# A change to a kernel

A Trainium2 kernel in raw Bass. Each change is traced through the code before it is run; then its result is given, and at the end why.

## The inputs

From the reference program:

~~~python
kernel_name = 'mk_audio_tower_d1_tok_audfeat256_r4_b17c08'
~~~

The reference program's inputs, by name, type and shape:

~~~text
x: float32 [32, 750, 64]
L0_tok_A_log: float32 [3, 64, 64]
L0_tok_D: float32 [3, 64]
L0_tok_W_dbc: float32 [3, 129, 64]
L0_tok_W_dt: float32 [3, 64, 1]
L0_tok_b_dt: float32 [3, 64]
L0_attn_Wqkv: float32 [192, 64]
L0_attn_bqkv: float32 [192]
L0_attn_Wproj: float32 [64, 64]
L0_attn_bproj: float32 [64]
L0_attn_temperature: float32 [1, 8, 1, 1]
L0_ffn_gate_w: float32 [64, 16]
L0_ffn_gate_b: float32 [16]
L0_ffn_w1: float32 [16, 64, 128]
L0_ffn_w2: float32 [16, 64, 128]
L0_ffn_w3: float32 [16, 128, 64]
~~~

## The kernel

This version passes the check below. Parts that the changes do not touch are left out, as marked.

~~~python
from contextlib import ExitStack
import concourse.bass as bass
from concourse import mybir
ALU = mybir.AluOpType
ACT = mybir.ActivationFunctionType
AXX = mybir.AxisListType.X
AXXY = mybir.AxisListType.XY
F32 = mybir.dt.float32
F32R = mybir.dt.float32r
BF16 = mybir.dt.bfloat16
I32 = mybir.dt.int32
BATCH, SEQ, C = 32, 750, 64
GROUPS, NB = 2, 8
NS = 64
LAYERS = 3
# ... lines 16 to 21 left out
TP = 94
TOK = 2 * TP
QC = 2 * TOK
# ... lines 25 to 29 left out
NE, HID = 16, 128
# ... lines 31 to 35 left out
FT, FTN = 120, 3
# ... lines 37 to 41 left out
PHASES = [(0, 0, 4), (0, 3000, 4), (0, 6000, 4), (0, 9000, 4), (1, 0, 4), (1, 3000, 4), (2, 0, 2), (2, 1496, 2)]
WIDTH = [750, 750, 748]
NP = len(PHASES)
UB = [sum(u for _, _, u in PHASES[:p]) for p in range(NP + 1)]
UNITS = UB[NP]
PH = [p for p in range(NP) for _ in range(PHASES[p][2])]
STATIC = 2
# ... lines 49 to 62 stand in the diff
    SCALE = float(D) ** 0.25
    with ExitStack() as ctx:
        def sb(name, shape, dt=F32):
            return ctx.enter_context(nc.sbuf_tensor(name, shape, dt))
        def sem(name):
            return ctx.enter_context(nc.semaphore(name))
        pairs = [ctx.enter_context(nc.psum_tensor(f"pair{i}", [128, 1024], F32)) for i in range(4)]
        bank = [pairs[i // 2][:, 512 * (i % 2):512 * (i % 2) + 512] for i in range(8)]
        big = sb("big", [128, 24000])
        with nc.sbuf_tensor("spread", [128, 4500], F32) as spread, nc.sbuf_tensor("work", [128, 8400], F32) as work:
# ... lines 73 to 81 left out
        ident, blocks, tri, slotno, temp, w0, bdt, dskip, wdt, A = (
# ... lines 83 to 90 left out
        w0pm = sb("w0pm", [128, LAYERS, 32])
# ... lines 92 to 107 left out
        smx = sb("smx", [128, 1])
# ... lines 109 to 112 left out
        fast = sb("fast", [64, 1])
        slow = sb("slow", [64, 1])
        rank = sb("rank", [64, 1])
        onehot = sb("onehot", [64, NS])
# ... lines 117 to 122 left out
        dA = two(0, 750)
        hC = [two(1500, 750), two(6000, 750, work)]
        PT, R, W = (work[:, 750 * i:750 * i + 750] for i in range(3))
        E = two(2250, 750, work)
        y0T = [work[:, at:at + 750] for at in (3750, 4500, 5250)]
# ... lines 128 to 132 left out
        St = two(3000, 750, spread)
        rowsd = nc.dram_tensor("rowsd", (2, 6, 750), F32, kind="Internal").ap()
        wdtc = sb("wdtc", [128, LAYERS])
        minus1 = sb("minus1", [128, 1])
        gsel = [sb(f"gsel{k}", [128, 128]) for k in range(2)]
        def pick(at, rows, n, count=2):
# ... lines 139 to 167 left out
        rw_p, mx_p, s_p, b_p, pl_p = sem("rw_p"), sem("mx_p"), sem("s_p"), sem("b_p"), sem("pl_p")
        abs_a, relu_a, exp_a, log_a, one_a = sem("abs_a"), sem("relu_a"), sem("exp_a"), sem("log_a"), sem("one_a")
        dk_a, sel_a, rw_a, sm_a = sem("dk_a"), sem("sel_a"), sem("rw_a"), sem("sm_a")
        p_v, t_v, y_v = sem("p_v"), sem("t_v"), sem("y_v")
        bu_v, sc_v, hc_v = sem("bu_v"), sem("sc_v"), sem("hc_v")
        sum_g, cor_g, dl_g, u_g = sem("sum_g"), sem("cor_g"), sem("dl_g"), sem("u_g")
        yp_g, xa_g = sem("yp_g"), sem("xa_g")
        rw_d = sem("rw_d")
        c_d, s_d = ([sem(f"{k}_d{i}") for i in range(2)] for k in "cs")
        dec_v, dec_p, dec_a = sem("dec_v"), sem("dec_p"), sem("dec_a")
        more_p, more_a, more_v, more_g = sem("more_p"), sem("more_a"), sem("more_v"), sem("more_g")
# ... lines 179 to 208 left out
        later += [(t[:, :], a[n]) for t, n in (
            (bqkv, "bqkv"), (bproj, "bproj"), (gateb, "gate_b"), (floor, "floor"), (ridx, "ridx"),
            (centering, "centering"), (averaging, "averaging"))]
# ... lines 212 to 218 stand in the diff
        NRV, NRA, GTN = 5, 3, 14
        FF = NE * 2
        PERIODS = NQ + 4
# ... lines 222 to 230 left out
        def xcols(l, c, w):
            return big[:, X_AT[l] + c:X_AT[l] + c + w]
        def unit(n):
            p = PH[n]
            l, c, _ = PHASES[p]
            return p, l, WIDTH[l], xcols(l, c + (n - UB[p]) * WIDTH[l], WIDTH[l])
        def of(t, n):
            at = 750 * (n % RING)
            return t[:, at:at + WIDTH[PHASES[PH[n]][0]]]
        def pooled(n):
            p, q = PH[n], n - UB[PH[n]]
            l, c, _ = PHASES[p]
            if l == 0:
                return xcols(1, (c // 750 + q) * 375, 375)
            if l == 1:
                return xcols(2, (c // 750 + q) * 374, 374).rearrange("p (b t) -> p b t", b=2)
            at = (c // 748 + q) * 4 * TOK
            return resid[:, at:at + 4 * TOK].rearrange("p (b t) -> p b t", b=4)[:, :, 0:NT]
        def source(p, n):
            if PHASES[p][0] == 1:
                return (p - 4) * 2 + (n - UB[p]) // 2, 2 * (n - UB[4]) + 1
            return p - 2, UB[p - 2] + 2 * (n - UB[p]) + 1
        def chain(n):
            p = PH[n] if n >= 0 else -1
# ... lines 255 to 262 stand in the diff
            if value > 0:
                eng.wait_ge(sem, value)
        def halves(t, l):
            if l == 0:
                s = t[:, 0:750].rearrange("p (t k) -> p t k", k=2)
                return s[:, :, 0], s[:, :, 1]
            s = t[:, 0:750].rearrange("p (b t) -> p b t", b=2)[:, :, 0:374].rearrange("p b (t k) -> p b t k", k=2)
            return s[:, :, :, 0], s[:, :, :, 1]
        def parts(t, l):
            return t[:, 0:375] if l == 0 else t[:, 0:374].rearrange("p (b t) -> p b t", b=2)
        def seqs(t, l):
            return t[:, 0:WIDTH[l]].rearrange("p (b t) -> p b t", t=LEN[l])
        def wait_alone(eng, sem, value):
            eng.wait_ge(sem, value)
            eng.sem_inc(waited, 1)
        block = ctx.enter_context(nc.Block())
        @block.sync
        def _(sp):
            def load(i):
                lo, hi = X_PARTS[i]
                g, at = divmod(lo, NB * SEQ)
# ... lines 284 to 290 stand in the diff
                sp.wait_ge(rw_a, k + 1)
                if k > 1:
# ... lines 293 to 311 stand in the diff
                        sp.dma_start(Ct[c_of % 2][64 * b:64 * b + 64, :, 0:w],
                                     rowsd[i:i + 1, 2 * b:2 * b + 2, 0:w].to_broadcast([64, STATIC, w]))\
                            .then_inc(c_d[c_of % 2], 16)
            load(0)
            sp.wait_ge(params_in, PARAMS)
# ... lines 317 to 366 left out
        def _(pe):
            pe.sem_inc(more_p, 1)
            def wide(dst, lhsT, rhs, w):
                pe.matmul(dst[:, 0:512], lhsT, rhs[:, 0:512], start=True, stop=True)
                return pe.matmul(dst[:, 512:w], lhsT, rhs[:, 512:w], start=True, stop=True)
            def x_ready(n):
                p, l, _, _ = unit(n)
                if l:
                    src_p, src_n = source(p, n)
                    pe.wait_ge(xa_g, src_n + 1)
                    pe.wait_ge(more_g, MG[src_p + 1])
                elif p == 0:
# ... lines 379 to 387 stand in the diff
                    for c in range(2):
                        mm = pe.matmul(bank[0][32 * c:32 * c + 32, 0:w // 2], rowsel[p % 2][:, :],
                                       x[:, w // 2 * c:w // 2 * c + w // 2], start=True, stop=True)
                if s_of is not None:
                    _, l, w, x = unit(s_of)
                    x_ready(s_of)
                    for c in range(2):
                        mm = pe.matmul(bank[0][64 + 32 * c:96 + 32 * c, 0:w // 2], w0pm[:, l, :],
                                       x[:, w // 2 * c:w // 2 * c + w // 2], start=True, stop=True)
                mm.then_inc(rw_p, 1)
            def mixed(n):
                p, _, w, x = unit(n)
                pe.wait_ge(dec_v, p * DECV + 8)
                after(pe, y_v, n)
                wide(pairs[3], mT2[p % 2][:, :], x, w).then_inc(mx_p, 1)
            def summed(n):
                _, _, w, _ = unit(n)
                pe.wait_ge(p_v, n + 1)
                wide(pairs[3], blocks, PT, w).then_inc(s_p, 1)
            def weighted_b(n, j):
                p, _, w, x = unit(n)
                pe.wait_ge(sel_a, p + 1)
                after(pe, hc_v, STATIC * (n - 1) + j + 1)
# ... lines 411 to 441 stand in the diff
            def extremes_spread(p):
                pe.wait_ge(dec_v, p * DECV + 2)
                pe.matmul(bank[0][:, 128:130], wdtr[0:1, PHASES[p][0], :], sext[0:1, :], start=True, stop=True)\
                    .then_inc(dec_p, 1)
            def bounds_transposed(p):
                pe.wait_ge(dec_a, p * DECA + 5)
                pe.transpose(bank[0][0:64, 256:384], amax2[:, :], ident[:, :]).then_inc(dec_p, 1)
            def ranks_and_quadratic(p):
                l = PHASES[p][0]
                pe.wait_ge(dec_v, p * DECV + 6)
                pe.matmul(bank[0][:, 400:401], tri[0:64, :], slow[:, :], start=True, stop=True)
                pe.matmul(bank[0][0:1, 402:403], slow[:, :], ones64[:, :], start=True, stop=True).then_inc(dec_p, 1)
                pe.wait_ge(dec_a, p * DECA + 6)
# ... lines 455 to 461 stand in the diff
            def more_slots(p):
                _, _, U = PHASES[p]
                last = UB[p + 1] - 1
                m = pe.value_load(count[0:1, p:p + 1], min_val=0, max_val=NS)
                with pe.If(m > STATIC):
                    pe.wait_ge(hc_v, STATIC * (last + 1))
                    pe.wait_ge(rw_a, EVENT_AT[last + 1])
                    pe.wait_ge(sm_a, TAKEN[last])
                    with pe.Fori(0, MORE) as i:
                        wait_alone(pe, more_a, i * (U + 1) + (MA[p] + 1))
                        for q in range(U):
# ... lines 473 to 535 stand in the diff
                pe.wait_ge(gt_v, r * GTN + GTN)
                if r + 1 < NQ:
                    pe.wait_ge(lg_v, r + 2)
                after(pe, dt_a, r)
                for t in range(4):
                    mm = pe.transpose(dispatchT(r)[:, TP * t:TP * t + TP],
# ... lines 542 to 716 left out
            for l in range(LAYERS):
                pe.matmul(bank[2][0:64, 128 * l:128 * l + 128].rearrange("p (k c) -> p k c", k=2), wtok[:, l, 1:65],
                          ident[0:64, 0:64].unsqueeze(1).to_broadcast([64, 2, 64]), start=True, stop=True)
                mm = pe.matmul(bank[3][0:64, 128 * l:128 * l + 128].rearrange("p (k c) -> p k c", k=2),
# ... lines 721 to 724 left out
            for l in range(LAYERS):
                mm = pe.matmul(bank[4][:, l:l + 1], wdtr[0:1, l, :], ident[0:1, 0:1], start=True, stop=True)
# ... lines 727 to 734 left out
        def _(act):
            act.sem_inc(more_a, 1)
            def softplus(n, part):
                _, l, w, _ = unit(n)
                z, d, e = St[n % 2][:, 0:w], of(delta, n), E[n % 2][:, 0:w]
                if part == 0:
                    act.wait_ge(s_d[n % 2], 32 * (n // 2 + 1))
                    after(act, dl_g, n - 1)
                    act.activation(e, z, ACT.Abs, bias=bdt[:, l:l + 1], scale=wdtc[:, l:l + 1]).then_inc(abs_a, 1)
# ... lines 744 to 754 stand in the diff
                    act.activation(W[:, 0:w], W[:, 0:w], ACT.Identity, bias=minus1[:, :]).then_inc(one_a, 1)
            def decay(n, j):
                p, l, w, _ = unit(n)
                act.wait_ge(dl_g, n + 1)
                after(act, sc_v, STATIC * (n - 1) + j + 1)
                act.wait_ge(dec_v, p * DECV + DECV)
                if j == 1 and n == UB[p] and p:
                    act.wait_ge(more_v, MV[p])
                if n == UB[p] and (p == 0 or PHASES[p - 1][0] != l):
                    act.activation(seqs(dA[j], l)[:, :, 0:1], zero[:, 0:w // LEN[l]].unsqueeze(2), ACT.Copy)
                act.activation(seqs(dA[j], l)[:, :, 1:], seqs(of(delta, n), l)[:, :, 1:], ACT.Exp,
                               scale=picked[p % 2][:, j:j + 1]).then_inc(dk_a, 1)
            def bounds(p):
                l = PHASES[p][0]
                act.wait_ge(dec_v, p * DECV + 3)
                act.activation(dn[:, :], nz[:, :], ACT.Abs, bias=bdt[:, l:l + 1], scale=-1.0).then_inc(dec_a, 1)
                act.wait_ge(dec_a, p * DECA + 1)
                act.activation(de[:, :], dn[:, :], ACT.Exp, scale=-1.0).then_inc(dec_a, 1)
                act.wait_ge(dec_a, p * DECA + 2)
                act.activation(dL[:, :], de[:, :], ACT.Ln, bias=1.0).then_inc(dec_a, 1)
                act.activation(rz[:, :], nz[:, :], ACT.Relu, bias=bdt[:, l:l + 1], scale=-1.0).then_inc(dec_a, 1)
            def exponents(p):
                act.wait_ge(dec_v, p * DECV + 4)
                act.activation(amax2[:, :], A[:, PHASES[p][0], :], ACT.Copy, scale=dmin[:, :]).then_inc(dec_a, 1)
# ... lines 779 to 784 stand in the diff
                    act.activation(sel[p % 2][j], blocks, ACT.Copy, scale=picked[p % 2][:, NS + j:NS + j + 1])
                for b in range(2):
                    blk = slice(64 * b, 64 * b + 64)
                    ins = act.activation(rowsel[p % 2][blk, 2 * b:2 * b + 2],
                                         picked[p % 2][blk, 2 * NS:2 * NS + STATIC], ACT.Copy)
                ins.then_inc(sel_a, 1)
# ... lines 791 to 807 stand in the diff
                m = act.value_load(count[0:1, p:p + 1], min_val=0, max_val=NS)
                with act.If(m > STATIC):
                    act.wait_ge(sc_v, STATIC * (last + 1))
                    with act.Fori(0, MORE) as i:
                        wait_alone(act, more_v, i * (3 * U) + MV[p])
                        for k in range(2):
                            ins = act.activation(gsel[k][:, :], blocks, ACT.Copy,
                                                 scale=picked[p % 2][:, bass.ds(i + (NS * (k + 1) + STATIC), 1)])
                        ins.then_inc(more_a, 1)
                        for q in range(U):
                            wait_alone(act, more_v, i * (3 * U) + (MV[p] + 3 * q))
                            act.activation(seqs(dA[1], l)[:, :, 1:], seqs(of(delta, UB[p] + q), l)[:, :, 1:], ACT.Exp,
                                           scale=picked[p % 2][:, bass.ds(i + STATIC, 1)]).then_inc(more_a, 1)
                with act.Else():
                    act.sem_inc(more_a, MORE * (U + 1))
# ... lines 823 to 867 stand in the diff
                after(act, dw_d[r % 2], 16 * (r // 2))
                act.activation(dT[r % 2][0:2 * NE, :], dispatchT(r), ACT.Copy).then_inc(dt_a, 1)
            def attention():
# ... lines 871 to 884 left out
                def second_deviation(r):
                    dst = xs[:, QC * r:QC * r + QC]
# ... lines 887 to 981 left out
        def _(v):
# ... lines 983 to 1014 left out
            def bc(t, m):
                return t.unsqueeze(len(t.shape)).to_broadcast(list(t.shape) + [m])
            def over(t, m, at):
                shape = list(t.shape)
                shape.insert(at, m)
                return t.unsqueeze(at).to_broadcast(shape)
# ... lines 1021 to 1059 stand in the diff
                v.wait_ge(mx_p, n + 1)
                after(v, s_p, n)
                v.tensor_tensor(PT[:, 0:w], pairs[3][:, 0:w], x, ALU.mult).then_inc(p_v, 1)
            def by_delta(n):
                _, _, w, _ = unit(n)
                v.wait_ge(s_p, n + 1)
                v.wait_ge(dl_g, n + 1)
                v.tensor_tensor(pairs[3][:, 0:w], pairs[3][:, 0:w], of(delta, n), ALU.mult).then_inc(t_v, 1)
            def output(n):
                _, l, w, x = unit(n)
                v.wait_ge(t_v, n + 1)
                after(v, xa_g, n - 2)
                v.scalar_tensor_tensor(y0T[n % 3][:, 0:w], pairs[3][:, 0:w], dskip[:, l:l + 1], x, ALU.add, ALU.mult)\
                    .then_inc(y_v, 1)
            def load(n, j):
                _, _, w, _ = unit(n)
                bu = pairs[1 + j][:, 0:w]
# ... lines 1077 to 1079 left out
            def recur(n, j):
                _, l, w, _ = unit(n)
                h = pairs[1 + j][:, 0:w]
                v.wait_ge(dk_a, STATIC * n + j + 1)
                v.wait_ge(bu_v, STATIC * n + j + 1)
                v.tensor_tensor_scan(h, dA[j][:, 0:w], h, 0.0, ALU.mult, ALU.add).then_inc(sc_v, 1)
            def read(n, j):
# ... lines 1087 to 1098 stand in the diff
                last = UB[p + 1] - 1
                m = v.value_load(count[0:1, p:p + 1], min_val=0, max_val=NS)
                with v.If(m > STATIC):
                    v.wait_ge(xa_g, last + 1)
# ... lines 1103 to 1141 stand in the diff
                if q == 0:
                    extremes(p)
                elif q == 1:
# ... lines 1145 to 1156 stand in the diff
                    lowest(s)
                    smallest_delta(s)
# ... lines 1159 to 1164 stand in the diff
                step = [0]
                l, x, d = lg[r % 2], ex[r % 2], dispatch[r % 2]
                first, m2, den = (small[:, k, :] for k in range(1, 4))
# ... lines 1168 to 1304 left out
                def add(j):
                    lo, hi = CHUNKS[j]
                    v.wait_ge(down_p, NE * (j + 1))
                    v.tensor_tensor(resid[:, lo:hi], resid[:, lo:hi], bank[4][:, 0:hi - lo], ALU.add).then_inc(add_v, 1)
# ... lines 1309 to 1326 left out
        def _(pool):
            pool.sem_inc(more_g, 1)
            def softplus(n):
                _, _, w, _ = unit(n)
                d, e = of(delta, n), E[n % 2][:, 0:w]
                pool.wait_ge(log_a, n + 1)
                pool.wait_ge(relu_a, n + 1)
                pool.tensor_tensor(d, d, R[:, 0:w], ALU.add).then_inc(sum_g, 1)
                pool.wait_ge(one_a, 2 * n + 2)
                pool.tensor_tensor(e, e, W[:, 0:w], ALU.subtract).then_inc(cor_g, 1)
                pool.wait_ge(cor_g, n + 1)
                pool.tensor_tensor(d, d, e, ALU.add).then_inc(dl_g, 1)
            def inputs(n):
# ... lines 1340 to 1345 stand in the diff
                if l < 2:
                    even, odd = halves(y0T[n % 3], l)
                    after(pool, xa_g, n)
                    pool.tensor_tensor(parts(pT, l), even, odd, ALU.add).then_inc(yp_g, 1)
                    pool.wait_ge(yp_g, n + 1)
# ... lines 1351 to 1358 stand in the diff
                m = pool.value_load(count[0:1, p:p + 1], min_val=0, max_val=NS)
                with pool.If(m > STATIC):
                    pool.wait_ge(xa_g, last + 1)
                    with pool.Fori(0, MORE) as i:
                        for q in range(U):
                            x = pooled(UB[p] + q)
                            wait_alone(pool, more_v, i * (3 * U) + (MV[p] + 3 * q + 3))
                            wait_alone(pool, more_g, i * (2 * U) + (MG[p] + 2 * q))
                            if l < 2:
                                even, odd = halves(hC[last % 2][1], l)
                                pool.tensor_tensor(parts(pT, l), even, odd, ALU.add).then_inc(more_g, 1)
                                wait_alone(pool, more_g, i * (2 * U) + (MG[p] + 2 * q + 1))
                                pool.tensor_tensor(x, x, parts(pT, l), ALU.add).then_inc(more_g, 1)
                            else:
                                pool.tensor_tensor(x, x, seqs(hC[last % 2][1], l), ALU.add).then_inc(more_g, 2)
                with pool.Else():
# ... lines 1375 to 1387 stand in the diff
                for t in qkv:
                    pool.memset(t[:, :, 64:72], 1.0)
                    ins = pool.memset(t[:, :, 136:144], 1.0)
# ... lines 1391 to 1417 left out
            pool.memset(zero[:, :], 0.0)
            pool.memset(fscale[:, 8:16], SCALE).then_inc(zeroed, 1)
# ... lines 1420 to 1426 stand in the diff
def products(eng, dst, t):
    at = 0
    for k in range(D):
        m = D - k
        ins = eng.tensor_tensor(dst[:, :, at:at + H * m].rearrange("p u (h d) -> p u h d", d=m),
                                t[:, :, :, 0:m], t[:, :, :, k:D], ALU.mult)
        at += H * m
    return ins
def shape_constants():
    import numpy as np
    f = np.float32
    half = np.arange(128) // 64
# ... lines 1439 to 1442 left out
    row = 0
# ... lines 1444 to 1461 left out
        "slotno": np.tile(np.arange(NS, dtype=f), (128, 1)), "ridx": np.tile(np.arange(NE, 0, -1, dtype=f), (128, 1)),
# ... lines 1463 to 1471 left out
    def rows(x, n=128):
        return np.tile(x.reshape(1, -1), (n, 1))
# ... lines 1474 to 1506 left out
~~~

## The check

Each version is built for the chip and then run in the instruction-level simulator with its race detector on. The run must end, and the outputs must be finite and agree with the reference within bounds. A version can fail by a data race, a semaphore race, a deadlock, NaN or inf, wrong values, a read of memory that it has not written, or a refusal by the build. The simulator fills memory that was never written with NaN and refuses most reads of bytes that still belong to an earlier tile. The race detector takes semaphore waits and drains, with what follows from them, as order. Queue order serves between TensorE's matmuls and transposes, except in the row-tile case below; on another engine it does not order a compute instruction's write after an earlier compute instruction's read, whatever the distance. It also counts as data races, when nothing orders them, two engines on one PSUM bank and 32-partition quadrant, reads included; two matmuls from different row tiles of one tiling mode into one bank and quadrant; and two Pool instructions in which different Q7 cores both read or both write the same 16 partitions, the cores being counted from each operand's start partition. A wait on an engine's compute instruction covers its earlier compute instructions. Most reads of SBUF or PSUM bytes last written under another tensor's name are refused, padding included.

## Change 1, to the kernel above

~~~diff
--- before.py
+++ after.py
@@ -49,14 +49,15 @@
 MORE = NS - STATIC
 RING = 7
 X_AT = [1500, 0, 9000]
-TAKES = [2 if PHASES[p][0] == 2 else 1 for p in PH]
+TAKES = [0 if PHASES[p][0] == 2 else 1 for p in PH]
 TAKEN = [sum(TAKES[:n + 1]) for n in range(UNITS)]
-LATE_Z = UB[NP - 1] - 2
+LAST = UB[NP - 1]
+Z_OF = UNITS
 ROWS = {-2: [(None, 0), (None, 1)]}
 for _n in range(-1, UNITS - 1):
-    ROWS[_n] = [(_n + 1, _n + 3 if _n + 3 < UB[NP - 1] else None)]
-    if _n == LATE_Z:
-        ROWS[_n] = [(_n + 1, UB[NP - 1]), (None, UB[NP - 1] + 1)]
+    ROWS[_n] = [(_n + 1, _n + 3 if _n + 3 < LAST else None)]
+    if _n == LAST - 2:
+        ROWS[_n].append((Z_OF + LAST, LAST + 1))
 EVENTS = [e for _n in sorted(ROWS) for e in ROWS[_n]]
 EVENT_AT = {_n: sum(len(ROWS[m]) for m in ROWS if m < _n) for _n in range(-2, UNITS + 1)}
 def program(nc, a, out):
@@ -212,7 +213,8 @@
         later += [(featw[:, :, :], a["featw"]), (w3[:, :, :], a["w3"])]
         PARAMS, LATER = 16 * len(first), 16 * len(later)
         X_PARTS = [(0, 750), (750, 1500), (1500, 2250), (2250, 3000), (3000, 6000), (6000, 9000), (9000, 12000)]
-        DECV, DECP, DECA = 10, 7, 6
+        DECV, DECP, DECA = 9, 7, 8
+        DP = [p * DECP - (p == NP - 1) for p in range(NP)]
         SLOT_UNITS = [MORE * n for n in UB]
         MP, MV, MG = ([1 + k * n for n in SLOT_UNITS] for k in (2, 3, 2))
         MA = [1 + MORE * (UB[p] + p) for p in range(NP + 1)]
@@ -255,8 +257,10 @@
             if n < 0 or p + 1 >= NP or PHASES[p][2] != 4:
                 return None, None
             return p + 1, n - UB[p]
+        def brief(n):
+            return n - (LAST - 2) if n in (LAST - 2, LAST - 1) else None
         def straight(n):
-            return next((p for p in (0, NP - 1) if UB[p] == n + 2), None)
+            return 0 if n == -2 else None
         def last_of(n):
             return PH[n] if n >= 0 and n + 1 == UB[PH[n] + 1] else None
         def after(eng, sem, value):
@@ -284,7 +288,9 @@
                 sp.dma_start(big[:, X_AT[0] + lo:X_AT[0] + hi], a["x"][:, g, at:at + hi - lo]).then_inc(x_in[i], 16)
             def landed(k):
                 for m, sems in zip(EVENTS[k], (c_d, s_d)):
-                    if m is not None:
+                    if m is not None and m >= Z_OF:
+                        sp.wait_ge(s_d[m % 2], 32 * ((m - Z_OF) // 2 + 1))
+                    elif m is not None:
                         sp.wait_ge(sems[m % 2], 32 * (m // 2 + 1))
             def spread_rows(k):
                 i, written = k % 2, 16 * sum(2 for e in EVENTS[:k + 1] for m in e if m is not None)
@@ -293,19 +299,20 @@
                     landed(k - 2)
                 for m, row, at, count in zip(EVENTS[k], (0, 4), (0, 64), (4, 2)):
                     if m is not None:
-                        half = unit(m)[2] // 2
+                        half = unit(m % Z_OF)[2] // 2
                         for c in range(2):
                             sp.dma_start(rowsd[i, row:row + count, half * c:half * c + half],
                                          rowsT[i][at + 32 * c:at + 32 * c + count, 0:half]).then_inc(rw_d, 16)
                 sp.wait_ge(rw_d, written)
                 c_of, s_of = EVENTS[k]
-                if s_of is not None:
-                    after(sp, relu_a, s_of - 1)
-                    for b in range(2):
-                        sp.dma_start(St[s_of % 2][64 * b:64 * b + 64, 0:unit(s_of)[2]],
-                                     rowsd[i, 4 + b:5 + b, 0:unit(s_of)[2]].to_broadcast([64, unit(s_of)[2]]))\
-                            .then_inc(s_d[s_of % 2], 16)
-                if c_of is not None:
+                for m, row in ((c_of - Z_OF if c_of is not None and c_of >= Z_OF else None, 0), (s_of, 4)):
+                    if m is not None:
+                        w = unit(m)[2]
+                        after(sp, relu_a, m - 1)
+                        for b in range(2):
+                            sp.dma_start(St[m % 2][64 * b:64 * b + 64, 0:w],
+                                         rowsd[i, row + b:row + b + 1, 0:w].to_broadcast([64, w])).then_inc(s_d[m % 2], 16)
+                if c_of is not None and c_of < Z_OF:
                     w = unit(c_of)[2]
                     after(sp, hc_v, STATIC * (c_of - 1))
                     for b in range(2):
@@ -379,9 +386,21 @@
                     pe.wait_ge(x_in[n], 16)
                 elif n == UB[p]:
                     pe.wait_ge(x_in[3 + p], 16)
+            def extreme_rows(p, dst):
+                l, c, U = PHASES[p]
+                w = WIDTH[l] // 2
+                for n in range(UB[p], UB[p + 1]):
+                    x_ready(n)
+                for i in range(2 * U):
+                    mm = pe.matmul(dst[32 * (i % 4):32 * (i % 4) + 32, 512 * (i // 4):512 * (i // 4) + w],
+                                   w0pm[:, l, :], xcols(l, c + i * w, w), start=True, stop=True)
+                return mm
             def rows(k):
                 c_of, s_of = EVENTS[k]
                 after(pe, rw_a, k)
+                if c_of is not None and c_of >= Z_OF:
+                    extreme_rows(NP - 1, bank[0]).then_inc(rw_p, 1)
+                    return
                 if c_of is not None:
                     p, _, w, x = unit(c_of)
                     pe.wait_ge(sel_a, p + 1)
@@ -411,31 +430,16 @@
                 wide(pairs[1 + j], sel[p % 2][j], x, w).then_inc(b_p, 1)
             def sums(n, part):
                 _, l, _, _ = unit(n)
-                if l < 2:
-                    if part == 0:
-                        after(pe, sm_a, TAKEN[n] - 1)
-                    pe.wait_ge(hc_v, STATIC * n + part + 1)
-                    for k, t in enumerate(halves(hC[n % 2][part], l)):
-                        mm = pe.matmul(parts(bank[1], l), ident, t, start=(part == 0 and k == 0),
-                                       stop=(part == 1 and k == 1))
-                    if part == 1:
-                        mm.then_inc(pl_p, 1)
-                else:
-                    after(pe, sm_a, TAKEN[n] - 2 + part)
-                    pe.wait_ge(hc_v, STATIC * (n + 1))
-                    for i, t in enumerate(hC[n % 2]):
-                        mm = pe.matmul(bank[1][:, 0:374], ident, t[:, 374 * part:374 * part + 374],
-                                       start=(i == 0), stop=(i == 1))
+                if l == 2:
+                    return
+                if part == 0:
+                    after(pe, sm_a, TAKEN[n] - 1)
+                pe.wait_ge(hc_v, STATIC * n + part + 1)
+                for k, t in enumerate(halves(hC[n % 2][part], l)):
+                    mm = pe.matmul(parts(bank[1], l), ident, t, start=(part == 0 and k == 0),
+                                   stop=(part == 1 and k == 1))
+                if part == 1:
                     mm.then_inc(pl_p, 1)
-            def extreme_rows(p):
-                l, c, U = PHASES[p]
-                w = WIDTH[l] // 2
-                for n in range(UB[p], UB[p + 1]):
-                    x_ready(n)
-                for i in range(2 * U):
-                    mm = pe.matmul(pairs[1][32 * (i % 4):32 * (i % 4) + 32, 512 * (i // 4):512 * (i // 4) + w],
-                                   w0pm[:, l, :], xcols(l, c + i * w, w), start=True, stop=True)
-                mm.then_inc(dec_p, 1)
             def extremes_row(p):
                 pe.wait_ge(dec_v, p * DECV + 1)
                 pe.matmul(bank[0][0:1, 0:128], smx[:, :], ident[:, :], start=True, stop=True).then_inc(dec_p, 1)
@@ -455,7 +459,7 @@
                 pe.matmul(bank[0][:, 0:128], wBTf[:, :], wCT[:, l, :], start=True, stop=True).then_inc(dec_p, 1)
             def picks(p):
                 l = PHASES[p][0]
-                pe.wait_ge(dec_v, p * DECV + 9)
+                pe.wait_ge(dec_a, p * DECA + 8)
                 for i, t in enumerate((AT, wBT, wCT)):
                     mm = pe.matmul(bank[0][:, NS * i:NS * i + NS], t[:, l, :], onehot[:, :], start=True, stop=True)
                 mm.then_inc(dec_p, 1)
@@ -473,63 +477,79 @@
                             _, _, w, x = unit(UB[p] + q)
                             wait_alone(pe, more_v, i * (3 * U) + (MV[p] + 3 * q))
                             wide(pairs[0], gsel[0][:, :], x, w).then_inc(more_p, 1)
-                            wide(pairs[2], gsel[1][:, :], x, w).then_inc(more_p, 1)
+                            wait_alone(pe, more_v, i * (3 * U) + (MV[p] + 3 * q + 2))
+                            wide(pairs[0], gsel[1][:, :], x, w).then_inc(more_p, 1)
                 with pe.Else():
                     pe.sem_inc(more_p, 2 * MORE * U)
                 pe.nop()
             def period(n):
                 here, nxt = n >= 0, 0 <= n + 1 < UNITS
                 p, q = chain(n)
+                k = brief(n)
                 s = straight(n)
-                old = n - 1 if n > 0 and last_of(n - 1) is None else None
-                if n > 0 and last_of(n - 1) is not None:
+                new = n > 0 and last_of(n - 1) is not None
+                old = n - 1 if n > 0 and not new else None
+                if new:
                     pe.wait_ge(more_v, MV[last_of(n - 1) + 1])
+                    summed(n + 1)
                 if q == 1:
                     extremes_spread(p)
-                if here:
+                elif k == 1:
+                    extremes_spread(NP - 1)
+                if here and not new:
                     weighted_b(n, 1)
+                if k == 1:
+                    bounds_transposed(NP - 1)
+                    ranks_and_quadratic(NP - 1)
+                    mixed(n + 1)
+                    picks(NP - 1)
                 if q in (1, 2):
                     pe.wait_ge(dec_v, p * DECV + (3, 8)[q - 1])
-                for k in range(EVENT_AT[n], EVENT_AT[n + 1]):
-                    rows(k)
+                for e in range(EVENT_AT[n], EVENT_AT[n + 1]):
+                    rows(e)
                 if old is not None:
                     sums(old, 0)
-                if nxt:
+                if k == 1:
+                    weighted_b(n + 1, 0)
+                if nxt and not new:
                     summed(n + 1)
-                if q is not None:
-                    pe.wait_ge(rw_a, EVENT_AT[n + 1])
                 if q == 0:
                     pe.wait_ge(hc_v, STATIC * n + 1)
-                    extreme_rows(p)
+                    extreme_rows(p, pairs[1]).then_inc(dec_p, 1)
+                    pe.wait_ge(rw_a, EVENT_AT[n + 1])
                 elif q == 1:
+                    pe.wait_ge(rw_a, EVENT_AT[n + 1])
                     bounds_transposed(p)
                 elif q == 2:
+                    pe.wait_ge(rw_a, EVENT_AT[n + 1])
                     picks(p)
                 if s is not None:
                     pe.wait_ge(rw_a, EVENT_AT[n + 1])
-                    after(pe, hc_v, STATIC * n + 1)
-                    extreme_rows(s)
+                    extreme_rows(s, pairs[1]).then_inc(dec_p, 1)
                     extremes_row(s)
                     extremes_spread(s)
                     bounds_transposed(s)
                     ranks_and_quadratic(s)
                     picks(s)
                     pe.wait_ge(dec_v, s * DECV + DECV)
-                if nxt and q != 0:
+                if nxt and q != 0 and k != 1:
                     weighted_b(n + 1, 0)
                 if old is not None:
                     sums(old, 1)
                 if q == 0:
-                    pe.wait_ge(dec_v, p * DECV + 1)
+                    extremes_row(p)
                     weighted_b(n + 1, 0)
-                if n + 2 < UNITS:
-                    mixed(n + 2)
-                if q == 0:
-                    extremes_row(p)
                 elif q == 1:
                     ranks_and_quadratic(p)
+                if k == 0:
+                    extremes_row(NP - 1)
+                elif n + 2 < UNITS:
+                    if last_of(n) is not None:
+                        sums(n, 0)
+                    mixed(n + 2)
                 if last_of(n) is not None:
-                    sums(n, 0)
+                    if nxt:
+                        weighted_b(n + 1, 1)
                     sums(n, 1)
                     more_slots(last_of(n))
             def dispatch_transposed(r):
@@ -744,11 +764,12 @@
                     after(act, sum_g, n)
                     act.activation(R[:, 0:w], z, ACT.Relu, bias=bdt[:, l:l + 1], scale=wdtc[:, l:l + 1])\
                         .then_inc(relu_a, 1)
-                else:
+                elif part == 1:
                     act.wait_ge(abs_a, n + 1)
                     act.activation(e, e, ACT.Exp, scale=-1.0).then_inc(exp_a, 1)
                     act.wait_ge(exp_a, n + 1)
                     act.activation(d, e, ACT.Ln, bias=1.0).then_inc(log_a, 1)
+                else:
                     after(act, cor_g, n)
                     act.activation(W[:, 0:w], e, ACT.Identity, bias=1.0).then_inc(one_a, 1)
                     act.wait_ge(one_a, 2 * n + 1)
@@ -779,6 +800,11 @@
             def fast_weights(p):
                 act.wait_ge(dec_v, p * DECV + 6)
                 act.activation(wBTf[:, :], wBT[:, PHASES[p][0], :], ACT.Copy, scale=fast[:, :]).then_inc(dec_a, 1)
+            def onehot_of(p):
+                act.wait_ge(dec_v, p * DECV + 7)
+                act.activation(onehot[:, :], slotno[0:64, :], ACT.Abs, bias=rank[:, :], scale=-1.0).then_inc(dec_a, 1)
+                act.wait_ge(dec_a, p * DECA + 7)
+                act.activation(onehot[:, :], onehot[:, :], ACT.Relu, bias=1.0, scale=-1.0).then_inc(dec_a, 1)
             def spread_weights(p):
                 act.wait_ge(dec_v, p * DECV + DECV)
                 for j in range(STATIC):
@@ -791,17 +817,16 @@
             def rows_out(k):
                 c_of, s_of = EVENTS[k]
                 at, to = 0 if c_of is not None else 64, 128 if s_of is not None else 64
-                half = max(unit(m)[2] for m in EVENTS[k] if m is not None) // 2
+                half = max(unit(m % Z_OF)[2] for m in EVENTS[k] if m is not None) // 2
                 act.wait_ge(rw_p, k + 1)
                 after(act, rw_d, 16 * sum(2 for e in EVENTS[:max(k - 1, 0)] for m in e if m is not None))
                 act.activation(rowsT[k % 2][at:to, 0:half], bank[0][at:to, 0:half], ACT.Copy).then_inc(rw_a, 1)
-            def sums_out(n, part):
-                p, l, _, _ = unit(n)
-                act.wait_ge(pl_p, TAKEN[n] - TAKES[n] + part + 1)
-                dst = pooled(n)
+            def sums_out(n):
+                _, l, _, _ = unit(n)
                 if l == 2:
-                    dst = dst[:, 2 * part:2 * part + 2, :]
-                act.activation(dst, parts(bank[1], min(l, 1)), ACT.Copy).then_inc(sm_a, 1)
+                    return
+                act.wait_ge(pl_p, TAKEN[n])
+                act.activation(pooled(n), parts(bank[1], l), ACT.Copy).then_inc(sm_a, 1)
             def more_slots(p):
                 l, _, U = PHASES[p]
                 last = UB[p + 1] - 1
@@ -823,45 +848,57 @@
                 act.nop()
             def period(n):
                 p, q = chain(n)
+                k = brief(n)
                 s = straight(n)
                 old = n - 1 if n > 0 and last_of(n - 1) is None else None
                 nxt = 0 <= n + 1 < UNITS
+                if k == 1:
+                    softplus(n + 1, 0)
+                    bounds(NP - 1)
                 if n >= 0:
                     decay(n, 1)
                 if q == 1:
                     bounds(p)
-                for k in range(EVENT_AT[n], EVENT_AT[n + 1]):
-                    rows_out(k)
+                elif q == 2:
+                    onehot_of(p)
+                if k == 1:
+                    exponents(NP - 1)
+                    softplus(n + 1, 1)
+                    fast_weights(NP - 1)
+                    softplus(n + 1, 2)
+                    onehot_of(NP - 1)
+                    spread_weights(NP - 1)
+                for e in range(EVENT_AT[n], EVENT_AT[n + 1]):
+                    rows_out(e)
                 if s is not None:
+                    softplus(n + 2, 0)
                     bounds(s)
-                    if s == 0:
-                        softplus(n + 2, 0)
                     exponents(s)
-                    if nxt:
+                    softplus(n + 2, 1)
+                    fast_weights(s)
+                    softplus(n + 2, 2)
+                    onehot_of(s)
+                    spread_weights(s)
+                if n == -1:
+                    decay(n + 1, 0)
+                if n + 2 < UNITS and s is None and k != 0:
+                    softplus(n + 2, 0)
+                    if q == 1:
+                        exponents(p)
+                    if k == 1:
                         decay(n + 1, 0)
-                    fast_weights(s)
-                    if s == 0:
-                        softplus(n + 2, 1)
-                    spread_weights(s)
-                if n + 2 < UNITS and s != 0:
-                    softplus(n + 2, 0)
-                if q == 1:
-                    exponents(p)
-                if n + 2 < UNITS and s != 0:
                     softplus(n + 2, 1)
-                if old is not None:
-                    sums_out(old, 0)
-                if nxt and s is None:
-                    decay(n + 1, 0)
-                if old is not None and TAKES[old] == 2:
-                    sums_out(old, 1)
+                    softplus(n + 2, 2)
                 if q == 1:
                     fast_weights(p)
-                elif q == 2:
+                if old is not None:
+                    sums_out(old)
+                if nxt and n >= 0 and k != 1:
+                    decay(n + 1, 0)
+                if q == 2:
                     spread_weights(p)
                 if last_of(n) is not None:
-                    for part in range(TAKES[n]):
-                        sums_out(n, part)
+                    sums_out(n)
                     more_slots(last_of(n))
             def dispatch_transposed(r):
                 act.wait_ge(dt_p, r + 1)
@@ -1021,39 +1058,37 @@
             def extremes(p):
                 l, _, U = PHASES[p]
                 w = WIDTH[l] // 2
-                v.wait_ge(dec_p, p * DECP + 1)
                 if U == 4:
+                    v.wait_ge(dec_p, DP[p] + 1)
                     src = pairs[1][:, :].rearrange("p (b t) -> p b t", b=2)[:, :, 0:w]
                     v.tensor_reduce(smx[:, :], src, AXXY, ALU.max).then_inc(dec_v, 1)
                 else:
-                    v.tensor_reduce(smx[:, :], pairs[1][:, 0:w], AXX, ALU.max).then_inc(dec_v, 1)
+                    v.wait_ge(rw_a, EVENT_AT[LAST - 1])
+                    v.tensor_reduce(smx[:, :], bank[0][:, 0:w], AXX, ALU.max).then_inc(dec_v, 1)
             def extremes_of_row(p):
-                v.wait_ge(dec_p, p * DECP + 2)
+                v.wait_ge(dec_p, DP[p] + 2)
                 row = bank[0][0:1, 0:128].rearrange("p (g c) -> p g c", c=32)
                 v.tensor_reduce(sext[:, 0:1], row[:, :, 0:2], AXXY, ALU.max, negate=True)
                 v.tensor_reduce(sext[:, 1:2], row[:, :, 2:4], AXXY, ALU.max).then_inc(dec_v, 1)
             def lowest(p):
-                v.wait_ge(dec_p, p * DECP + 3)
+                v.wait_ge(dec_p, DP[p] + 3)
                 v.tensor_reduce(nz[:, :], bank[0][:, 128:130], AXX, ALU.max).then_inc(dec_v, 1)
             def smallest_delta(p):
                 v.wait_ge(dec_a, p * DECA + 4)
                 v.tensor_scalar(dmin[:, :], dL[:, :], de[:, :], rz[:, :], ALU.min, ALU.add).then_inc(dec_v, 1)
             def classes(p):
-                v.wait_ge(dec_p, p * DECP + 4)
+                v.wait_ge(dec_p, DP[p] + 4)
                 v.tensor_reduce(amx[:, :], bank[0][0:64, 256:384], AXX, ALU.max).then_inc(dec_v, 1)
                 v.wait_ge(dec_v, p * DECV + 5)
                 v.tensor_scalar(fast[:, :], amx[:, :], EXP_ZERO, None, ALU.is_le)
                 v.tensor_scalar(slow[:, :], amx[:, :], EXP_ZERO, None, ALU.is_gt).then_inc(dec_v, 1)
             def ranked_and_quadratic(p):
-                v.wait_ge(dec_p, p * DECP + 6)
-                v.tensor_copy(rank[:, :], bank[0][0:64, 400:401])
+                v.wait_ge(dec_p, DP[p] + 6)
+                v.scalar_tensor_tensor(rank[:, :], fast[:, :], 2.0 * NS, bank[0][0:64, 400:401], ALU.mult, ALU.add)
                 v.tensor_copy(count[:, p:p + 1], bank[0][0:1, 402:403]).then_inc(dec_v, 1)
                 v.tensor_tensor(mT2[p % 2][:, :], bank[0][:, 0:128], blocks, ALU.mult).then_inc(dec_v, 1)
-                v.wait_ge(dec_v, p * DECV + 8)
-                v.tensor_scalar(onehot[:, :], slotno[0:64, :], rank[:, :], slow[:, :], ALU.is_equal, ALU.mult)\
-                    .then_inc(dec_v, 1)
             def picks(p):
-                v.wait_ge(dec_p, p * DECP + 7)
+                v.wait_ge(dec_p, DP[p] + 7)
                 v.tensor_copy(picked[p % 2][:, :], bank[0][:, 0:3 * NS]).then_inc(dec_v, 1)
             def product(n):
                 _, _, w, x = unit(n)
@@ -1087,12 +1122,19 @@
                 p, _, w, _ = unit(n)
                 v.wait_ge(c_d[n % 2], 32 * (n // 2 + 1))
                 v.wait_ge(sc_v, STATIC * n + j + 1)
-                if n > 1:
+                if n > 1 and TAKES[n - 2]:
                     v.wait_ge(pl_p, TAKEN[n - 2])
+                elif n > 1:
+                    v.wait_ge(xa_g, n - 1)
                 if j == 1 and n == UB[p] + 1 and p:
                     v.wait_ge(more_g, MG[p])
                 v.tensor_tensor(hC[n % 2][j][:, 0:w], pairs[1 + j][:, 0:w], Ct[n % 2][:, j, 0:w], ALU.mult)\
                     .then_inc(hc_v, 1)
+            def last_add():
+                n = UNITS - 1
+                v.wait_ge(yp_g, n + 1)
+                v.wait_ge(hc_v, STATIC * (n + 1))
+                v.tensor_tensor(pooled(n), pooled(n), seqs(hC[n % 2][1], 2), ALU.add).then_inc(xa_g, 1)
             def more_slots(p):
                 l, _, U = PHASES[p]
                 w = WIDTH[l]
@@ -1103,39 +1145,49 @@
                     with v.Fori(0, MORE) as i:
                         for q in range(U):
                             at = i * (3 * U)
-                            bu, h = pairs[0][:, 0:w], hC[last % 2][1][:, 0:w]
+                            t, h = pairs[0][:, 0:w], hC[last % 2][1][:, 0:w]
                             wait_alone(v, more_p, i * (2 * U) + (MP[p] + 2 * q + 1))
-                            v.tensor_tensor(bu, bu, of(u, UB[p] + q), ALU.mult).then_inc(more_v, 1)
+                            v.tensor_tensor(t, t, of(u, UB[p] + q), ALU.mult).then_inc(more_v, 1)
                             wait_alone(v, more_a, i * (U + 1) + (MA[p] + q + 2))
                             wait_alone(v, more_g, i * (2 * U) + (MG[p] + 2 * q))
                             wait_alone(v, more_v, at + (MV[p] + 3 * q + 1))
-                            v.tensor_tensor_scan(h, dA[1][:, 0:w], bu, 0.0, ALU.mult, ALU.add).then_inc(more_v, 1)
+                            v.tensor_tensor_scan(h, dA[1][:, 0:w], t, 0.0, ALU.mult, ALU.add).then_inc(more_v, 1)
                             wait_alone(v, more_p, i * (2 * U) + (MP[p] + 2 * q + 2))
                             wait_alone(v, more_v, at + (MV[p] + 3 * q + 2))
-                            v.tensor_tensor(h, h, pairs[2][:, 0:w], ALU.mult).then_inc(more_v, 1)
+                            v.tensor_tensor(h, h, t, ALU.mult).then_inc(more_v, 1)
                 with v.Else():
                     v.sem_inc(more_v, 3 * MORE * U)
                 v.nop()
             def period(n):
                 here, nxt = n >= 0, 0 <= n + 1 < UNITS
                 p, q = chain(n)
+                k = brief(n)
                 s = straight(n)
                 if here:
                     load(n, 0)
+                if q == 2:
+                    ranked_and_quadratic(p)
+                if n == 0:
+                    recur(n, 0)
+                if nxt and k != 1:
+                    product(n + 1)
                 if q == 1:
                     lowest(p)
-                elif q == 2:
-                    ranked_and_quadratic(p)
-                if nxt:
-                    product(n + 1)
+                elif k == 1:
+                    lowest(NP - 1)
                 if here:
-                    recur(n, 0)
+                    if n:
+                        recur(n, 0)
                     load(n, 1)
                 if q == 1:
                     smallest_delta(p)
+                elif k == 1:
+                    smallest_delta(NP - 1)
                 if here:
                     read(n, 0)
-                if nxt:
+                if k == 1:
+                    classes(NP - 1)
+                elif nxt:
                     by_delta(n + 1)
                 if here:
                     recur(n, 1)
@@ -1145,12 +1197,23 @@
                     classes(p)
                 elif q == 2:
                     picks(p)
-                if nxt:
+                if k == 0:
+                    extremes(NP - 1)
+                elif k == 1:
+                    ranked_and_quadratic(NP - 1)
+                if nxt and k != 1:
                     output(n + 1)
                 if here:
                     read(n, 1)
                 if q == 0:
                     extremes_of_row(p)
+                if k == 0:
+                    extremes_of_row(NP - 1)
+                elif k == 1:
+                    picks(NP - 1)
+                    product(n + 1)
+                    by_delta(n + 1)
+                    output(n + 1)
                 if s is not None:
                     extremes(s)
                     extremes_of_row(s)
@@ -1159,6 +1222,8 @@
                     classes(s)
                     ranked_and_quadratic(s)
                     picks(s)
+                if n + 1 == UNITS:
+                    last_add()
                 if last_of(n) is not None:
                     more_slots(last_of(n))
             def gating(r):
@@ -1340,6 +1405,10 @@
                 _, _, _, x = unit(n)
                 pool.wait_ge(dl_g, n + 1)
                 pool.tensor_tensor(of(u, n), of(delta, n), x, ALU.mult).then_inc(u_g, 1)
+            def first_part(n):
+                pool.wait_ge(y_v, n + 1)
+                pool.wait_ge(hc_v, STATIC * n + 1)
+                pool.tensor_tensor(pooled(n), seqs(y0T[n % 3], 2), seqs(hC[n % 2][0], 2), ALU.add).then_inc(yp_g, 1)
             def add(n):
                 _, l, _, _ = unit(n)
                 pool.wait_ge(y_v, n + 1)
@@ -1351,8 +1420,10 @@
                     pool.wait_ge(sm_a, TAKEN[n])
                     pool.tensor_tensor(pooled(n), pooled(n), parts(pT, l), ALU.add).then_inc(xa_g, 1)
                 else:
-                    pool.wait_ge(sm_a, TAKEN[n])
-                    pool.tensor_tensor(pooled(n), pooled(n), seqs(y0T[n % 3], l), ALU.add).then_inc(xa_g, 1)
+                    first_part(n)
+                    pool.wait_ge(yp_g, n + 1)
+                    pool.wait_ge(hc_v, STATIC * (n + 1))
+                    pool.tensor_tensor(pooled(n), pooled(n), seqs(hC[n % 2][1], 2), ALU.add).then_inc(xa_g, 1)
             def more_slots(p):
                 l, _, U = PHASES[p]
                 last = UB[p + 1] - 1
@@ -1375,13 +1446,19 @@
                     pool.sem_inc(more_g, 2 * MORE * U)
                 pool.nop()
             def period(n):
+                if n > 0 and n >= LAST - 2:
+                    add(n - 1)
+                    if last_of(n - 1) is not None:
+                        more_slots(last_of(n - 1))
                 if 0 <= n + 1 < UNITS:
                     softplus(n + 1)
                     inputs(n + 1)
-                if n > 0:
+                if 0 < n < LAST - 2:
                     add(n - 1)
                     if last_of(n - 1) is not None:
                         more_slots(last_of(n - 1))
+                if n + 1 == UNITS:
+                    first_part(n)
             def attention():
                 pool.wait_ge(xa_g, UNITS)
                 pool.wait_ge(more_g, MG[NP])
@@ -1420,7 +1497,6 @@
             pool.memset(resid[:, :], 0.0)
             for n in range(-2, UNITS):
                 period(n)
-            add(UNITS - 1)
             more_slots(NP - 1)
             attention()
             experts()
~~~

### Trace

1. The diff, hunk by hunk.
- Constants: `TAKES` becomes 0 for layer 2. `LAST`, `Z_OF` and `ROWS` move the last z rows into one shared event.
- Counts: `DECV` 10→9, `DECA` 6→8, `DP` added for `dec_p`.
- Helpers: `brief(n)` is new, and `straight` keeps only n = -2.
- sync: `landed` and `spread_rows` handle m ≥ `Z_OF` (`St`, `s_d`, `rowsd`).
- PE: `extreme_rows` takes a destination, `rows` may write the extremes in bank 0, `sums` returns for layer 2, `picks` waits on `dec_a`, more slots use `pairs[0]` twice, and the period is reordered.
- ACT: softplus has three parts, `onehot_of` is new, `sums_out` is one part, and the period is reordered.
- V: `extremes` splits on U, `rank` comes from `scalar_tensor_tensor`, `read` may wait on `xa_g`, `last_add` is new, and more slots reuse `t`.
- Pool: `first_part` is new, and `add` moves earlier near the end.

2. Numbers. The unit counts are 4,4,4,4,4,4,2,2, so `UB` = [0,4,8,12,16,20,24,26,28], `UNITS` = 28, `NP` = 8, `LAST` = 26 and `Z_OF` = 28. `ROWS[-2]` has 2 events, each n from -1 to 23 has one, and `ROWS[24]` = [(25, None), (54, 27)]. `EVENT_AT[25]` is 2 + 25 + 2 = 29.

3. Decision counts. V increments `dec_v` by extremes 1, row 2, lowest 3, delta 4, amx 5, slow 6, count 7, mT2 8 and picks 9. That matches `DECV` = 9, and `mixed` waits for +8. ACT: bounds gives 4, exponents 5, fast weights 6, onehot 7 and 8, matching `DECA` = 8. `dec_p` for a chained phase has rows 1, row 2, spread 3, transpose 4, ranks 5 and 6, picks 7. Phase 7 has no dedicated first increment, which `DP[7]` = 48 accounts for.

4. Start, n = -2. ACT issues two `rows_out`, then `softplus(0, 0)`, bounds and exponents. PE issues `extreme_rows(0, pairs[1])` after `rw_a` 2. V's `extremes(0)` has U = 4 and waits `dec_p` ≥ 1. ACT's Abs waits `s_d[0]` ≥ 32, which sync supplies from event 0. At n = -1 ACT does `decay(0, 0)`, whose `dec_v` ≥ 9 comes from `picks(0)`. The start proceeds.

5. Is `rank` legal and ordered? `scalar_tensor_tensor(rank, fast, 2.0 * NS, bank[0][0:64, 400:401], mult, add)` has one PSUM input, within the one-PSUM-input rule. `fast` was written before `dec_v` +6, PE waits for +6 before `ranks_and_quadratic`, and V waits `dec_p` +6. Fast entries get rank ≥ 128, so relu(1 - |rank - slot|) is 0 there; a slow entry gives 1 at its slot. Equivalent to the old equality for integer ranks.

6. Middle chain, phase 0 → 1 (n = 0..3). At n = 0 PE waits `hc_v` ≥ 1, writes extremes to `pairs[1]`, waits `rw_a`, and `extremes_row(1)` waits `dec_v` ≥ 10 before `weighted_b(1, 0)` overwrites `pairs[1]`. At n = 1 the spread matmul writes bank 0 after the previous period's `rw_a` wait, and `rows` comes after `dec_v` +3. At n = 2 `rows` waits +8 and `picks` waits `dec_a` +8. At n = 3 `rows` waits `sel_a` ≥ 2, which follows `dec_v` +9, so V's read of bank 0 is finished. No conflict found.

7. Phase boundary, n = 3 → 4. PE issues `sums(3, 0)`, `mixed(5)`, `weighted_b(4, 1)` with `hc_v` ≥ 8, `sums(3, 1)` and more slots. `weighted_b(4, 1)` writes `pairs[2]`, which more slots no longer touch. The second product into `pairs[0]` waits for `more_v` `+ 3 * q + 2`, after the scan has read it. V's last multiply waits for the matching `more_p`. Then `summed(5)` waits `p_v` ≥ 6, from `product(5)`, which V issues after its own more slots. This closes.

8. Which phases reach the new branch in `extremes`? The test is `if U == 4`, and the other branch is `v.wait_ge(rw_a, EVENT_AT[LAST - 1])` followed by a reduce of `bank[0]`. It is meant for phase 7, called as `extremes(NP - 1)` when k == 0 (n = 24). Phase 6 also has U = 2. Is phase 6 reached by the chain? At n = 20, `PH[20]` = 5, `PHASES[5][2]` = 4 and 5 + 1 < 8, so `chain(20)` = (6, 0). V's period has `if q == 0: extremes(p)`, hence `extremes(6)`, which takes the else branch.

9. What does V wait for there? It needs `rw_a` ≥ 29 in period 20. `rw_a` rises by one per `rows_out`. By the end of ACT's period 20 it is `EVENT_AT[21]` = 2 + 22 = 24. Can ACT and PE run on to 29 without V? Event 26 is `ROWS[23]`, c_of = 24, a unit of phase 6. Its `rows` does `pe.wait_ge(sel_a, p + 1)`, that is `sel_a` ≥ 7. That increment comes from `spread_weights(6)` after `dec_v` ≥ 6·9 + 9 = 63.

10. `dec_v` stands at 54 when V enters `extremes(6)`, and its 55th increment is on the reduce behind the wait. PE blocks even sooner: at n = 20 it writes `extreme_rows(6, pairs[1]).then_inc(dec_p, 1)`, waits `rw_a` ≥ 24, then `extremes_row(6)` waits `dec_v` ≥ 55. V waits for PE's later rows through ACT, and PE waits for V. The cycle is closed, with no other incrementer of `dec_v` or `rw_a` in the printed code. V cannot pass by an earlier `rw_a` value, since 24 < 29.

11. Remaining places, briefly. The `read` of units 26 and 27 waits `xa_g` ≥ n - 1 for n - 2's add, which is consistent. `last_add` waits `yp_g` ≥ 28, and `add` or `first_part` gives one `yp_g` per unit. Event (54, 27) fills bank 0 on four column groups, from which ACT copies 128 partitions. These all lie after period 20 and are never reached. The left-out lines (`load`, the dispatch code) do not bear on the cycle.

12. Weighing. Up to unit 20 the traced orders hold, and no earlier race was found. The branch on U rather than on the phase makes `extremes(6)` wait for events that depend on its own result. This is certain on every schedule. The forecast is a deadlock at V's wait on `rw_a` in period 20.

Verdict before the run: it deadlocks (chance of passing: 3 in 100).

### Result

The version failed with a data race.

~~~text
PsumBankConflict: PSUM bank conflict (core 0): PE WRITE(pair0) and the earlier DVE READ(pair0) both use PSUM bank 0, partitions 0-31, and nothing orders them: the earlier instruction is DVE instruction #35 and engine PE is only synchronized with DVE instructions through #34.
Prior Instruction I-6805 : DVE TensorTensor out=[dt.float32@quad0_set:[[128, 128], [1, 128]]] in=[dt.float32@pair0_set:[[1024, 128], [1, 128]], dt.float32@packed_set+128:[[849, 128], [1, 128]]] op=AluOpType.mult  update:S[dec_v]++1
Current Instruction I-643 :  PE Matmult wait:S[dec_a]>=8 out=[dt.float32@pair0_set:[[1024, 128], [1, 64]]] in=[dt.float32@onehot_set:[[64, 64], [1, 64]], dt.float32@AT_set:[[384, 64], [1, 128]]] start_tensor_calc=True stop_tensor_calc=True tile_size=(64, 128) tile_position=(0, 0) 
~~~

## Trying a fix

The message: a PE matmul of `onehot` with `AT` into `pair0` is unordered after DVE #35, the multiply of `bank[0][:, 0:128]` by `blocks`. Those are `picks` and the `mT2` write in `ranked_and_quadratic`. `picks` now waits only for `dec_a` +8. That count follows `onehot_of`, which needs `dec_v` +7, the `count` copy; `mT2` gives +8. The changed wait in `picks` set it off. Chained phases wait +8 in `period`, phase 7 in `mixed`; phase 0 has neither. `picks` must wait for +8 itself, which serves every caller.

Steps 8 to 10 found a separate fault, still ahead: `extremes(6)` has U = 2 and waits for `rw_a` 29. Only phase 7 may use bank 0; phase 6 must wait on `dec_p` and reduce `pairs[1]`.

~~~diff
--- before.py
+++ after.py
@@ -460,4 +460,5 @@
             def picks(p):
                 l = PHASES[p][0]
+                pe.wait_ge(dec_v, p * DECV + 8)
                 pe.wait_ge(dec_a, p * DECA + 8)
                 for i, t in enumerate((AT, wBT, wCT)):
@@ -1059,8 +1060,11 @@
                 l, _, U = PHASES[p]
                 w = WIDTH[l] // 2
+                if p + 1 < NP:
+                    v.wait_ge(dec_p, DP[p] + 1)
                 if U == 4:
-                    v.wait_ge(dec_p, DP[p] + 1)
                     src = pairs[1][:, :].rearrange("p (b t) -> p b t", b=2)[:, :, 0:w]
                     v.tensor_reduce(smx[:, :], src, AXXY, ALU.max).then_inc(dec_v, 1)
+                elif p + 1 < NP:
+                    v.tensor_reduce(smx[:, :], pairs[1][:, 0:w], AXX, ALU.max).then_inc(dec_v, 1)
                 else:
                     v.wait_ge(rw_a, EVENT_AT[LAST - 1])
~~~

The added wait covers the `mT2` read, and V reaches +8 without needing `picks`, so no cycle arises. Phase 6 then waits for `dec_p` 43, given by its own `extreme_rows` into `pairs[1]`, and `weighted_b(21, 0)` still follows the reduce through `extremes_row`. Phase 7 keeps `rw_a` 29 and no own `dec_p` step. The main risk is a further fault in the reordered periods 24 to 27 or in left-out lines; recounting those waits found no cycle. Chance of passing: 77 in 100.

The patched version passed the check.

The run confirms that the patched version passes in the simulator; it was not run on a chip. The wait cures the race, and the other callers of `picks` already had that order. The `extremes` hunk was never tried alone. Nothing of the change is given up. "no own `dec_p` step" is false: phase 7 gives six, lacking only the one after `extreme_rows`. "Only phase 7 may use bank 0" holds only for the reduce in `extremes`: other steps use bank 0 in every phase, such as `extremes_row`.

## Why change 1 failed

The deciding rule is the check's: two engines on one PSUM bank and quadrant need order. Before the change, `p * DECV + 9` was reached by V's own onehot instruction, after the multiply. The Trainium skill's PSUM page says that a TensorE write and a VectorE read that meet in one bank and quadrant raise `PSUM_COLLISION`, and that the reader mostly gets wrong data. Whether the two would meet in this kernel on a chip was not measured. For `extremes(6)` the rule is that a wait must not need an increment that can come only after that wait; formerly every phase waited on `dec_p`.

The trace in hindsight. Step 4 ended with "The start proceeds" without following PE's `picks(0)` and its wait. Step 3 had the needed numbers, "count 7, mT2 8", and step 5 looked at `rank` but not at the `dec_v` value that `onehot_of` awaits. Step 6 checked the chained path, and the trace did not ask whether the start path has such a wait. Comparing the removed `dec_v` + 9 with `act.wait_ge(dec_v, p * DECV + 7)` would have shown the gap. Step 12's "Up to unit 20 the traced orders hold, and no earlier race was found" overlooked the race in PE's `picks(0)`, so the verdict named the wrong failure.

The deadlock of steps 8 to 10 recounts correctly: `extremes(6)` needs `rw_a` 29 while 24 is reachable, and PE needs `dec_v` 55. No run showed it, since the race stopped the failing version first.

To carry over. When a producer moves to another engine and a consumer's wait moves with it, list what the old wait also covered, here the old engine's PSUM read for `mT2`, and check every path that reaches the consumer, the start path included.
